# Convolution-phase row copies for the scatter, a deeper output-network pipeline, fewer staged chunks and an earlier-phase wait before the prefetch

A Trainium2 kernel in raw Bass, reviewed for correctness before it was run.

## The reference

~~~python
import numpy as np
import jax
import jax.numpy as jnp
def _softmax(x, axis=-1):
    return jax.nn.softmax(x, axis=axis)
def _gelu(x):
    return jax.nn.gelu(x, approximate=True)
def _silu(x):
    return jax.nn.silu(x)
def _sigmoid(x):
    return jax.nn.sigmoid(x)
def _layernorm(x, axis=-1, eps=1e-05):
    m = jnp.mean(x, axis=axis, keepdims=True)
    v = jnp.var(x, axis=axis, keepdims=True)
    return (x - m) / jnp.sqrt(v + eps)
def _scatter_add(tgt, idx, src, axis=0):
    return tgt.at[idx].add(src)
def _segment_sum(src, seg, n):
    return jax.ops.segment_sum(src, seg, n)
kernel_name = 'mk_gnn_preln_d2_gnn_r64_a2e471'
def setup_inputs(seed: int=0):
    np.random.seed(seed)
    _w = jnp.asarray
    def _rec_inputs():
        import jax
        import jax.numpy as jnp
        _gk = jax.random.key(seed)
        x = -0.0003713 + 1 * jax.random.normal(jax.random.fold_in(_gk, 1), (100000, 128), jnp.float32)
        src = jax.random.randint(jax.random.fold_in(_gk, 2), (50000,), 0, 100000, jnp.int32)
        dst = jax.random.randint(jax.random.fold_in(_gk, 3), (50000,), 0, 100000, jnp.int32)
        _o = jnp.argsort(dst, stable=True)
        src = src[_o]
        dst = dst[_o]
        edge_attr_20 = jax.random.uniform(jax.random.fold_in(_gk, 12), (50000, 20), jnp.float32, 0.0, 1)
        edge_weight = jax.random.uniform(jax.random.fold_in(_gk, 13), (50000,), jnp.float32, 0.0, 0.999998)
        return (x, src, dst, edge_attr_20, edge_weight)
    x, src, dst, edge_attr_20, edge_weight = _rec_inputs()
    def _L0_gnn_setup():
        import jax, jax.numpy as jnp
        import numpy as np
        N_NODES = 100000
        N_EDGES = 25000
        IN_DIM = 128
        HEADS = 4
        OUT_C = 32
        NEG_SLOPE = 0.2
        key = jax.random.key(seed)
        ks = jax.random.split(key, 8)
        x = jax.random.normal(ks[0], (N_NODES, IN_DIM), dtype=jnp.float32)
        s = float(np.sqrt(2.0 / (IN_DIM + HEADS * OUT_C)))
        W_l = jax.random.normal(ks[1], (IN_DIM, HEADS * OUT_C), dtype=jnp.float32) * s
        b_l = jnp.zeros((HEADS * OUT_C,), dtype=jnp.float32)
        W_r = jax.random.normal(ks[2], (IN_DIM, HEADS * OUT_C), dtype=jnp.float32) * s
        b_r = jnp.zeros((HEADS * OUT_C,), dtype=jnp.float32)
        att = jax.random.normal(ks[3], (HEADS, OUT_C), dtype=jnp.float32) * float(np.sqrt(2.0 / (HEADS + OUT_C)))
        bias = jnp.zeros((HEADS * OUT_C,), dtype=jnp.float32)
        src = jax.random.randint(ks[4], (N_EDGES,), 0, N_NODES, dtype=jnp.int64)
        dst = jax.random.randint(ks[5], (N_EDGES,), 0, N_NODES, dtype=jnp.int64)
        dst = jnp.where(dst == src, (dst + 1) % N_NODES, dst)
        return {'x': x, 'W_l': W_l, 'b_l': b_l, 'W_r': W_r, 'b_r': b_r, 'att': att, 'bias': bias, 'src': src, 'dst': dst}
    _L0_gnn_all = _L0_gnn_setup()
    _L0_gnn_in = {k: v for k, v in _L0_gnn_all.items() if k in ('W_l', 'b_l', 'W_r', 'b_r', 'att', 'bias')}
    del _L0_gnn_all
    def _L1_gnn_setup():
        import jax, jax.numpy as jnp
        import numpy as np
        LOG2 = float(np.log(2.0))
        def shifted_softplus(x):
            return jax.nn.softplus(x) - LOG2
        key = jax.random.key(seed)
        ks = jax.random.split(key, 12)
        n_atoms, n_edges = (20000, 10000)
        n_atom_basis, n_rbf, n_filters = (128, 20, 128)
        s = lambda fan_in: 1.0 / np.sqrt(fan_in)
        return {'x': jax.random.normal(ks[0], (n_atoms, n_atom_basis), jnp.float32), 'f_ij': jax.random.uniform(ks[1], (n_edges, n_rbf), jnp.float32), 'rcut_ij': jax.random.uniform(ks[2], (n_edges,), jnp.float32), 'idx_i': jnp.sort(jax.random.randint(ks[3], (n_edges,), 0, n_atoms)), 'idx_j': jax.random.randint(ks[4], (n_edges,), 0, n_atoms), 'W_in2f': jax.random.normal(ks[5], (n_atom_basis, n_filters), jnp.float32) * s(n_atom_basis), 'Wf1': jax.random.normal(ks[6], (n_rbf, n_filters), jnp.float32) * s(n_rbf), 'bf1': jnp.zeros((n_filters,), jnp.float32), 'Wf2': jax.random.normal(ks[7], (n_filters, n_filters), jnp.float32) * s(n_filters), 'bf2': jnp.zeros((n_filters,), jnp.float32), 'Wo1': jax.random.normal(ks[8], (n_filters, n_atom_basis), jnp.float32) * s(n_filters), 'bo1': jnp.zeros((n_atom_basis,), jnp.float32), 'Wo2': jax.random.normal(ks[9], (n_atom_basis, n_atom_basis), jnp.float32) * s(n_atom_basis), 'bo2': jnp.zeros((n_atom_basis,), jnp.float32)}
    _L1_gnn_all = _L1_gnn_setup()
    _L1_gnn_in = {k: v for k, v in _L1_gnn_all.items() if k in ('W_in2f', 'Wf1', 'bf1', 'Wf2', 'bf2', 'Wo1', 'bo1', 'Wo2', 'bo2')}
    del _L1_gnn_all
    return {'x': x, 'src': src, 'dst': dst, 'edge_attr_20': edge_attr_20, 'edge_weight': edge_weight, 'L0_gnn_W_l': _L0_gnn_in['W_l'], 'L0_gnn_b_l': _L0_gnn_in['b_l'], 'L0_gnn_W_r': _L0_gnn_in['W_r'], 'L0_gnn_b_r': _L0_gnn_in['b_r'], 'L0_gnn_att': _L0_gnn_in['att'], 'L0_gnn_bias': _L0_gnn_in['bias'], 'L1_gnn_W_in2f': _L1_gnn_in['W_in2f'], 'L1_gnn_Wf1': _L1_gnn_in['Wf1'], 'L1_gnn_bf1': _L1_gnn_in['bf1'], 'L1_gnn_Wf2': _L1_gnn_in['Wf2'], 'L1_gnn_bf2': _L1_gnn_in['bf2'], 'L1_gnn_Wo1': _L1_gnn_in['Wo1'], 'L1_gnn_bo1': _L1_gnn_in['bo1'], 'L1_gnn_Wo2': _L1_gnn_in['Wo2'], 'L1_gnn_bo2': _L1_gnn_in['bo2']}
def reference(x, src, dst, edge_attr_20, edge_weight, L0_gnn_W_l, L0_gnn_b_l, L0_gnn_W_r, L0_gnn_b_r, L0_gnn_att, L0_gnn_bias, L1_gnn_W_in2f, L1_gnn_Wf1, L1_gnn_bf1, L1_gnn_Wf2, L1_gnn_bf2, L1_gnn_Wo1, L1_gnn_bo1, L1_gnn_Wo2, L1_gnn_bo2):
    import jax
    import jax.numpy as jnp
    def _L0_gnn_ref(x, W_l, b_l, W_r, b_r, att, bias, src, dst):
        import jax, jax.numpy as jnp
        import numpy as np
        N_NODES = 100000
        N_EDGES = 25000
        IN_DIM = 128
        HEADS = 4
        OUT_C = 32
        NEG_SLOPE = 0.2
        N = x.shape[0]
        H, C = att.shape
        x_l = (x @ W_l + b_l).reshape(N, H, C)
        x_r = (x @ W_r + b_r).reshape(N, H, C)
        loop = jnp.arange(N, dtype=src.dtype)
        s = jnp.concatenate([src, loop])
        d = jnp.concatenate([dst, loop])
        m = x_l[s] + x_r[d]
        m = jnp.where(m >= 0, m, NEG_SLOPE * m)
        e = jnp.einsum('ehc,hc->eh', m, att)
        seg_max = jax.ops.segment_max(e, d, num_segments=N)
        e = jnp.exp(e - seg_max[d])
        denom = jax.ops.segment_sum(e, d, num_segments=N)
        alpha = e / denom[d]
        out = jax.ops.segment_sum(alpha[:, :, None] * x_l[s], d, num_segments=N)
        return out.reshape(N, H * C) + bias
    def _L1_gnn_ref(x, f_ij, rcut_ij, idx_i, idx_j, W_in2f, Wf1, bf1, Wf2, bf2, Wo1, bo1, Wo2, bo2):
        import jax, jax.numpy as jnp
        import numpy as np
        LOG2 = float(np.log(2.0))
        def shifted_softplus(x):
            return jax.nn.softplus(x) - LOG2
        n_atoms = x.shape[0]
        h = x @ W_in2f
        Wij = shifted_softplus(f_ij @ Wf1 + bf1) @ Wf2 + bf2
        Wij = Wij * rcut_ij[:, None]
        msg = h[idx_j] * Wij
        agg = jax.ops.segment_sum(msg, idx_i, num_segments=n_atoms)
        out = shifted_softplus(agg @ Wo1 + bo1) @ Wo2 + bo2
        return out
    h = jnp.maximum(_layernorm(x, axis=-1), 0.0)
    x = x + _L0_gnn_ref(h, L0_gnn_W_l, L0_gnn_b_l, L0_gnn_W_r, L0_gnn_b_r, L0_gnn_att, L0_gnn_bias, src, dst)
    h = jnp.maximum(_layernorm(x, axis=-1), 0.0)
    x = x + _L1_gnn_ref(h, edge_attr_20, edge_weight, src, dst, L1_gnn_W_in2f, L1_gnn_Wf1, L1_gnn_bf1, L1_gnn_Wf2, L1_gnn_bf2, L1_gnn_Wo1, L1_gnn_bo1, L1_gnn_Wo2, L1_gnn_bo2)
    return x
_drawn_inputs = setup_inputs
def setup_inputs(seed=0):
    import zlib
    import numpy as np
    out = dict(_drawn_inputs(seed))
    spreads = {'L0_gnn_b_l': (0.0, 0.1),
     'L0_gnn_b_r': (0.0, 0.8),
     'L0_gnn_bias': (0.0, 0.1),
     'L1_gnn_bf1': (0.0, 0.8),
     'L1_gnn_bf2': (0.0, 0.62),
     'L1_gnn_bo1': (0.0, 0.1),
     'L1_gnn_bo2': (0.0, 0.1)}
    factors = {'edge_attr_20': 3.116, 'edge_weight': 2.974}
    for name, (base, spread) in spreads.items():
        noise = np.random.default_rng([zlib.crc32(name.encode()), seed]).standard_normal(out[name].shape)
        drawn = base * np.exp(spread * noise) if base else spread * noise
        out[name] = jnp.asarray(drawn.astype(out[name].dtype))
    for name, factor in factors.items():
        out[name] = (out[name] * factor).astype(out[name].dtype)
    return out
~~~

## The kernel before

This version passed the check below.

Parts that the change does not touch are left out, as marked.

~~~python
from contextlib import ExitStack
import concourse.bass as bass
from concourse import mybir
P = 128
F = 128
HEADS = 4
HC = F // HEADS
TILES = 4
C = TILES * P
J = 16
GROUP = J * P
QUADS = J // 4
J_ACT = J - 2
RX = 4
RN = 2
EPS = 1e-5
SLOPE = 0.2
SKIP = 1 << 20
PRE = 8
EARLY = (2, 2)
DEPTH = 24
GSEM = 4
STAGED = 12
ALU = mybir.AluOpType
ACT = mybir.ActivationFunctionType
F32 = mybir.dt.float32
BF16 = mybir.dt.bfloat16
I32 = mybir.dt.int32
def turn(k, u):
    return k + u // 2 + 1
def gnn(nc, x, src, dst, edge_attr, edge_weight, W_l, b_l, W_r, b_r, att, bias,
        W_in, Wf1, bf1, Wf2, bf2, Wo1, bo1, Wo2, bo2, out):
    N = x.shape[0]
    E = src.shape[0]
    RBF = edge_attr.shape[1]
    NC = -(-E // C)
    NC += NC % 2
    NG = -(-N // GROUP)
    FULL = E // C
    REST = E - FULL * C
    assert NG == NC // 2
    assert REST and NC == FULL + 1 and NC < P and NC >= 6 and NG >= 4
    x1_dram = nc.dram_tensor("x1_dram", (N, F), F32).ap()
    x1_end_dram = nc.dram_tensor("x1_end_dram", (NC, P, TILES * F), F32).ap()
    sum_dram = nc.dram_tensor("sum_dram", (N + C, F), F32).ap()
    goes_dram = nc.dram_tensor("goes_dram", (NC, C), BF16).ap()
    src_dram = nc.dram_tensor("src_dram", (NC, C), F32).ap()
    keep_dram = nc.dram_tensor("keep_dram", (NC + 1, C), BF16).ap()
    weight_dram = nc.dram_tensor("weight_dram", (NC, C), F32).ap()
    attr_dram = nc.dram_tensor("attr_dram", (NC * C, RBF), F32).ap()
    stage_dram = nc.dram_tensor("stage_dram", (STAGED, 2, P, TILES * F), F32).ap()
    with ExitStack() as ctx:
        def sb(name, shape, dt=F32):
            return ctx.enter_context(nc.sbuf_tensor(name, shape, dt))
        def two(name, shape, dt=F32):
            return [sb(f"{name}{i}", shape, dt) for i in range(2)]
        def sem(name):
            return ctx.enter_context(nc.semaphore(name))
        def sems(name, n=2):
            return [sem(f"{name}{i}") for i in range(n)]
        bank = [ctx.enter_context(nc.psum_tensor(f"bank{i}", [P, 512], F32)) for i in range(8)]
# ... lines 62 to 99 left out
        with ExitStack() as place:
            def at(name, shape, dt=F32):
                return place.enter_context(nc.sbuf_tensor(name, shape, dt))
# ... lines 103 to 127 left out
        with ExitStack() as place:
            def at(name, shape, dt=F32):
                return place.enter_context(nc.sbuf_tensor(name, shape, dt))
# ... lines 131 to 143 left out
            bo1_all = at("bo1_all", [P, P])
            bo2_all = at("bo2_all", [P, F])
            heads = at("heads", [P, F])
        with ExitStack() as place:
            def at2(name, shape, dt=F32):
                return [at(f"{name}{i}", shape, dt) for i in range(2)]
            b_x = at2("b_x", [P, TILES * F])
            b_fa = at2("b_fa", [P, TILES * 32])
            b_goes = at2("b_goes", [P, C], BF16)
            b_w = at2("b_w", [P, C])
            b_src = at2("b_src", [P, C])
            b_y = at2("b_y", [P, TILES * F])
            b_n = at("b_n", [P, TILES * F])
            b_h = at("b_h", [P, C])
            b_f = at("b_f", [P, P])
            b_abs = at("b_abs", [P, C])
            b_exp = at("b_exp", [P, C])
            b_ln = at("b_ln", [P, C])
            b_s1 = at("b_s1", [P, C])
            b_end = at2("b_end", [P, TILES])
            b_fill = at2("b_fill", [P, C])
            b_t = at("b_t", [P, C])
            b_msg = at("b_msg", [P, C])
            b_rows = at2("b_rows", [P, 3, TILES * F], BF16)
            b_rest = at("b_rest", [P, TILES * F])
            b_same = at2("b_same", [P, TILES, C], BF16)
            b_before = at("b_before", [P, TILES * P], BF16)
            b_sum = at2("b_sum", [P, TILES * F])
            b_dup = at("b_dup", [P, TILES])
            b_at = at2("b_at", [P, TILES], I32)
            b_col = at2("b_col", [P, 2 * TILES])
        with ExitStack() as place:
            f_abs_out = at2("f_abs_out", [P, 512])
            f_exp_out = at2("f_exp_out", [P, 512])
            f_ln_out = at2("f_ln_out", [P, 512])
            f_ssp_out = at2("f_ssp_out", [P, 512])
            f_sums = d_n + [at(f"f_sums{i}", [P, J * F]) for i in range(RX - RN)]
        a_xs = [sb(f"a_xs{i}", [P, TILES * F]) for i in range(DEPTH)]
        a_xd = [sb(f"a_xd{i}", [P, TILES * F]) for i in range(DEPTH - 4 * (PRE - RX))]
        with ExitStack() as place:
            f_pre = [place.enter_context(nc.sbuf_tensor(f"f_pre{i}", [P, J * F], F32)) for i in range(PRE - RX)] + d_x
        a_xd += [sb(f"a_xd{i}", [P, TILES * F]) for i in range(len(a_xd), DEPTH)]
        load_first = sem("load_first"); load_const = sem("load_const"); pool_setup = sem("pool_setup")
        load_raw = sem("load_raw"); load_weight = sem("load_weight")
        pool_step = sem("pool_step"); sync_step = sem("sync_step")
        setup = sem("setup")
        weights_ready = sem("weights_ready")
        keep_ready = sem("keep_ready"); index_turned = sem("index_turned")
# ... lines 192 to 207 left out
        score_mm = sem("score_mm"); run_carry = sem("run_carry"); run_scan = sem("run_scan")
        score_dif = sem("score_dif"); abs_dif = sem("abs_dif")
        exp_down = sem("exp_down"); exp_abs = sem("exp_abs"); exp_up = sem("exp_up")
        decay = sem("decay"); weighted = sem("weighted"); den_scan = sem("den_scan"); sum_scan = sem("sum_scan")
        den_log = sem("den_log"); den_rec = sem("den_rec")
        att_out = sem("att_out"); out_turned = sem("out_turned")
        x1_ready = sem("x1_ready")
        b_x_ld = sems("b_x_ld"); b_fa_ld = sems("b_fa_ld"); b_goes_ld = sems("b_goes_ld"); b_w_ld = sems("b_w_ld")
        b_src_ld = sems("b_src_ld"); sidx_ld = sems("sidx_ld"); b_col_ld = sems("b_col_ld")
        x1_scattered = sems("x1_scattered"); added = sems("added")
        ones_set = sem("ones_set"); b_six = sem("b_six"); b_sumdif = sem("b_sumdif"); b_sq = sem("b_sq")
        b_var = sem("b_var"); b_logv = sem("b_logv"); b_rstd = sem("b_rstd"); b_shift = sem("b_shift")
        b_norm = sem("b_norm"); b_y_ready = sem("b_y_ready")
        b_fa_turned = sem("b_fa_turned"); b_f_ready = sem("b_f_ready"); b_z1 = sem("b_z1")
        b_abs_done = sem("b_abs_done"); b_exp_done = sem("b_exp_done"); b_ln_done = sem("b_ln_done")
        b_s1_ready = sem("b_s1_ready"); b_turned = sem("b_turned"); b_h_ready = sem("b_h_ready")
        b_hf = sem("b_hf"); b_filter = sem("b_filter"); b_masked = sem("b_masked")
        b_fill_ready = sem("b_fill_ready"); b_t_ready = sem("b_t_ready"); b_msg_ready = sem("b_msg_ready")
        b_msg_turned = sem("b_msg_turned"); b_part1 = sem("b_part1"); b_rest1 = sem("b_rest1"); b_part2 = sem("b_part2"); b_part3 = sem("b_part3"); b_same_ready = sem("b_same_ready")
        b_before_ready = sem("b_before_ready"); b_count = sem("b_count"); b_dup_ready = sem("b_dup_ready")
        b_at_ready = sem("b_at_ready"); b_summed = sem("b_summed"); b_sum_ready = sem("b_sum_ready")
        f_x1_ld = sems("f_x1_ld", RX); f_sum_ld = sems("f_sum_ld", RX); out_stored = sems("out_stored", RN)
        f_turned = sem("f_turned"); f_abs = sem("f_abs")
        f_exp = sem("f_exp"); f_ln = sem("f_ln"); f_s = sem("f_s"); f_y = sem("f_y"); f_out = sem("f_out")
        N_FIRST = 7
        N_CONST = 8
        N_RAW = 9
        in_slot = [len(range(i, NG, RN)) for i in range(RN)]
        HALF = NC // 2
        bound = N - 1
        ROUNDS = (NG - 1 - RX) // RX
        BATCH = PRE // RX
        assert J == 4 * TILES and PRE % RX == 0 and PRE + RX < ROUNDS * RX
        def early(s):
            return EARLY[s] * F
        def late(s):
            return 16 * (TILES - EARLY[1 - s])
        def node_rows(a, g):
            start = g * GROUP if not isinstance(g, int) or g < NG - 1 else N - GROUP
            return a[bass.ds(start, GROUP), :].rearrange("(p j) f -> p (j f)", p=P)
        block = ctx.enter_context(nc.Block())
        @block.sync
        def _(sp):
# ... lines 251 to 255 left out
            const(wl[:, :], W_l, load_first)
            const(wo2[:, :], Wo2, load_first)
            const(cols[:, 5:6], bo1.rearrange("(f o) -> f o", o=1), load_first)
            for n, a in enumerate((b_l, bias, bo2)):
# ... lines 260 to 291 left out
            def step_a(t):
# ... lines 293 to 299 left out
                if 3 <= t < NC + 3:
                    sp.wait_ge(x1_ready, t - 2)
                    if t >= 5:
                        sp.wait_ge(end_stored[1 - s], 16 * ((t - 5) // 2 + 1))
                    sp.sem_inc(sync_step, 1)
                    sp.dma_start(x1_end_dram[t - 3:t - 2, :, :].rearrange("o p f -> (o p) f"),
                                 a_xo[(t - 3) % 4][:, :]).then_inc(end_stored[1 - s], 16)
                if t % 2 and t < NC:
                    clear(t // 2)
                if t + DEPTH - 4 in staged:
                    g = t + DEPTH - 4
                    i = staged.index(g)
                    if i:
                        sp.wait_ge(stage_loaded, 32 * i)
                        sp.sem_inc(sync_step, 1)
                    for sent in (norm_src, norm_dst, x1_ready):
                        sp.wait_ge(sent, g - DEPTH + 1)
                        sp.sem_inc(sync_step, 1)
                    sp.dma_start(a_xs[g % DEPTH][:, :], stage_dram[i, 0, :, :]).then_inc(stage_loaded, 16)
                    sp.dma_start(a_xd[g % DEPTH][:, :], stage_dram[i, 1, :, :]).then_inc(stage_loaded, 16)
            for i in range(RN):
                sp.wait_ge(x1_stored[i], 16 * in_slot[i])
                sp.sem_inc(sync_step, 1)
            sp.wait_ge(stage_stored, 32 * STAGED)
            sp.sem_inc(sync_step, 1)
            for t in range(NC + 3):
                step_a(t)
            for s in range(2):
                sp.wait_ge(end_stored[s], 16 * HALF)
                sp.wait_ge(early_scattered[s], 16 * EARLY[s] * HALF)
            sp.wait_ge(index_ready, 4)
            def load_rows_b(k, u, t0):
                s = u % 2
                t = 2 * k + u
                if t0 >= 2:
                    sp.wait_ge(b_y_ready, t - 1)
                    sp.sem_inc(sync_step, 1)
                    sp.wait_ge(b_masked, t - 1)
                    sp.sem_inc(sync_step, 1)
                    sp.wait_ge(x1_scattered[s], late(s) * turn(k, u - 2))
                    sp.sem_inc(sync_step, 1)
                sp.dma_start(b_x[s][:, :], x1_end_dram[bass.ds(NC - 1 - t, 1), :, :].rearrange("o p f -> (o p) f")).then_inc(b_x_ld[s], 16)
                sp.dma_start(b_end[s][:, :], ends[:, bass.ds(TILES * (NC - 1 - t), TILES)]).then_inc(b_x_ld[s], 16)
                sp.dma_start(sidx[s][:, :], index[:, bass.ds(12 * (NC - 1 - t) + 8, 4)]).then_inc(sidx_ld[s], 16)
                if t0 >= 2:
                    sp.wait_ge(b_fa_turned, t - 1)
                    sp.sem_inc(sync_step, 1)
                sp.dma_start(b_fa[s][:, :].rearrange("p (j r) -> p j r", j=TILES)[:, :, 0:RBF],
                             attr_dram[bass.ds((NC - 1 - t) * C, C), :].rearrange("(j p) r -> p j r", p=P)).then_inc(b_fa_ld[s], 16)
            def step_b(k, u, t0, ahead=True):
                s = u % 2
                t = 2 * k + u
                if ahead:
                    load_rows_b(k, u + 1, t0 + 1)
                if t0 >= 2:
                    sp.wait_ge(b_msg_ready, t - 1)
                    sp.sem_inc(sync_step, 1)
                sp.dma_start(b_goes[s][:, :], goes_dram[bass.ds(NC - 1 - t, 1), :].broadcast_to([P, C])).then_inc(b_goes_ld[s], 16)
                sp.dma_start(b_w[s][:, :], weight_dram[bass.ds(NC - 1 - t, 1), :].broadcast_to([P, C])).then_inc(b_w_ld[s], 16)
                if t0 >= 2:
                    sp.wait_ge(b_at_ready, t - 1)
                    sp.sem_inc(sync_step, 1)
                sp.dma_start(b_src[s][:, :], src_dram[bass.ds(NC - 1 - t, 1), :].broadcast_to([P, C])).then_inc(b_src_ld[s], 16)
                sp.dma_start(b_col[s][:, :], columns[:, bass.ds(8 * (NC - 1 - t), 8)]).then_inc(b_col_ld[s], 16)
# ... lines 364 to 371 left out
            for s in range(2):
                sp.wait_ge(x1_scattered[s], late(s) * HALF)
            def load_sums(g, slot):
                sp.dma_start(f_sums[slot][:, :], node_rows(sum_dram, g)).then_inc(f_sum_ld[slot], 16)
            def load_x1(g, slot):
                sp.dma_start(d_x[slot][:, :], node_rows(x1_dram, g)).then_inc(f_x1_ld[slot], 16)
            def step_f(g, slot, more=True):
                if more or g + RX < NG:
                    sp.wait_ge(f_turned, QUADS * g + QUADS)
                    load_sums(g + RX, slot)
                if not isinstance(g, int) or PRE <= g + RX - 1 < NG:
                    load_x1(g + RX - 1, (slot - 1) % RX)
                sp.wait_ge(f_out, QUADS * g + QUADS)
                sp.dma_start(node_rows(out, g), d_x1[slot % RN][:, :]).then_inc(out_stored[slot % RN], 16)
            for g in range(PRE):
                sp.dma_start(f_pre[g][:, :], node_rows(x1_dram, g)).then_inc(f_x1_ld[g // BATCH], 16)
            for s in range(2):
                sp.wait_ge(added[s], 64 * HALF)
            for g in range(RX):
                load_sums(g, g)
            for g in range(PRE):
                step_f(g, g % RX)
            with sp.Fori(PRE // RX, ROUNDS) as m:
                for i in range(RX):
                    step_f(m * RX + i, i)
            for g in range(ROUNDS * RX, NG):
                if g == NG - 1:
# ... lines 399 to 403 left out
        def _(pool):
# ... lines 405 to 413 left out
            def by_chunk(i, r0, r1, a):
                pool.dma_start(raw[r0:r1, i, :], a.rearrange("(r c) -> r c", c=C)).then_inc(load_raw, 16)
            def part(i, r, c0, a):
                pool.dma_start(raw[r:r + 1, i, c0:c0 + a.shape[0]], a.rearrange("(o c) -> o c", o=1)).then_inc(load_raw, 16)
            by_chunk(0, 0, FULL, src[0:FULL * C])
            part(0, FULL, 0, src[FULL * C:E])
# ... lines 420 to 456 left out
            def gather_src(t, h):
# ... lines 458 to 464 left out
                for j in (2 * h, 2 * h + 1):
                    pool.indirect_dma_start(a_xs[t % DEPTH][:, j * F:(j + 1) * F], None, x, column(t, j)).then_inc(gathered[t % GSEM], 16)
            def gather_dst(t, h):
                if h == 0 and t >= DEPTH:
# ... lines 469 to 472 left out
                for j in (2 * h, 2 * h + 1):
                    pool.indirect_dma_start(a_xd[t % DEPTH][:, j * F:(j + 1) * F], None, x, column(t, TILES + j)).then_inc(gathered[t % GSEM], 16)
            def early_scatters(t):
                s = t % 2
# ... lines 477 to 483 left out
            def gather_stage(i, j):
# ... lines 485 to 488 left out
                for rows, n in ((a_xs, 0), (a_xd, TILES)):
                    pool.indirect_dma_start(rows[slot][:, j * F:(j + 1) * F], None, x, column(staged[i], n + j)).then_inc(stage_gathered[i % 2], 16)
                if j == TILES - 1 and i >= 1:
                    store_stage(i - 1)
            def store_stage(i):
                pool.wait_ge(stage_gathered[i % 2], 128 * (i // 2 + 1))
                if i >= 1:
                    pool.wait_ge(stage_stored, 32 * i)
                pool.sem_inc(pool_step, 1)
                for n, rows in enumerate((a_xs, a_xd)):
                    pool.dma_start(stage_dram[i, n, :, :], rows[DEPTH - 1 - i % 2][:, :]).then_inc(stage_stored, 16)
            ahead = [(gather_stage, i, j) for i in range(STAGED) for j in range(TILES)]
            ahead += [(gather, t, h) for t in range(DEPTH) for gather in (gather_src, gather_dst) for h in range(2)]
            for n, (gather, t, h) in enumerate(ahead):
                group = RX + 1 + n * (NG - RX - 3) // len(ahead)
                if n == 0 or group != RX + 1 + (n - 1) * (NG - RX - 3) // len(ahead):
                    pool.wait_ge(d_x1_ready, QUADS * group)
                    pool.sem_inc(pool_step, 1)
                if n == TILES * STAGED:
                    store_stage(STAGED - 1)
                    pool.wait_ge(stage_stored, 32 * STAGED)
                    pool.sem_inc(pool_step, 1)
                gather(t, h)
            for i in range(RN):
                pool.wait_ge(x1_stored[i], 16 * in_slot[i])
                pool.sem_inc(pool_step, 1)
            rest = [(gather, t, h) for t in range(DEPTH, NC) if t not in staged for gather in (gather_src, gather_dst) for h in range(2)]
            done = 0
            for t in range(NC):
                early_scatters(t)
                until = min(len(rest), -(-len(rest) * (t + 1) // (NC - 8)))
                for gather, g, h in rest[done:until]:
                    gather(g, h)
                done = max(done, until)
            pool.wait_ge(cleared, 16 * NG)
            def scatters(k, u):
                s = u % 2
                pool.wait_ge(sidx_ld[s], 16 * turn(k, u))
                pool.wait_ge(b_x_ld[s], 32 * turn(k, u))
                pool.sem_inc(pool_step, 1)
                for j in range(EARLY[1 - s], TILES):
                    pool.indirect_dma_start(x1_dram, bass.IndirectOffsetOnAxis(ap=sidx[s][:, j:j + 1], axis=0),
                                            b_x[s][:, j * F:(j + 1) * F], None,
                                            bounds_check=bound, oob_is_err=False).then_inc(x1_scattered[s], 16)
            def adds(k, u, first=False):
                s = u % 2
                pool.wait_ge(b_at_ready, 2 * k + u + 1)
                pool.wait_ge(b_sum_ready, 2 * k + u + 1)
                if not first:
                    pool.wait_ge(added[1 - s], 64 * turn(k, u - 1))
                pool.sem_inc(pool_step, 1)
                for j in range(TILES):
                    pool.indirect_dma_start(sum_dram, bass.IndirectOffsetOnAxis(ap=b_at[s][:, j:j + 1], axis=0),
                                            b_sum[s][:, j * F:(j + 1) * F], None, compute_op=ALU.add).then_inc(added[s], 16)
            for u in range(4):
                scatters(0, u)
# ... lines 545 to 571 left out
        ONE = slice(0, 1)
        @block.vector
        def _(dve):
# ... lines 575 to 579 left out
            def output_bias():
                dve.wait_ge(load_first, 16 * N_FIRST)
                dve.wait_ge(pool_setup, 2)
                dve.tensor_scalar(bo1_all[:, :], ident[:, :], 0.0, cols[:, 5:6], ALU.mult, ALU.add)
                dve.tensor_scalar(cols[:, 6:7], cols[:, 5:6], -1.0, None, ALU.mult).then_inc(weights_ready, 1)
                dve.wait_ge(index_turned, 1)
                for j in range(TILES):
# ... lines 587 to 611 left out
            def edge_weights():
# ... lines 613 to 622 left out
                dve.tensor_scalar(neg_att[:, :], heads[:, :], cols[:, 0:1], -1.0, ALU.mult, ALU.mult)
                dve.tensor_tensor(cols[:, 3:4], cols[:, 1:2], cols[:, 2:3], ALU.add).then_inc(weights_ready, 1)
            def index_columns():
                dve.wait_ge(index_turned, 4)
# ... lines 627 to 793 left out
            def sums_b(k, u, t0):
                s = u % 2
                dve.wait_ge(b_x_ld[s], 32 * turn(k, u))
                if t0 >= 2:
                    dve.wait_ge(b_norm, 2 * k + u - 1)
                dve.tensor_tensor(b_y[s][:, :], b_x[s][:, :], bo_row[:, :], ALU.subtract).then_inc(b_y_ready, 1)
                dve.wait_ge(b_y_ready, 2 * k + u + 1)
                for j in range(TILES):
                    last = dve.bn_stats(stat_e[s]["six"][:, j, :], b_y[s][:, j * F:(j + 1) * F])
# ... lines 803 to 813 left out
            def step_b(k, u, t0, ahead=True, front=True, mid=True, back=True):
# ... lines 815 to 817 left out
                if mid:
                    dve.wait_ge(b_hf, t)
                    dve.wait_ge(b_goes_ld[o], 16 * turn(k, u - 1))
                    dve.tensor_tensor_scan(b_fill[o][:, ::-1], b_goes[o][:, ::-1], bank[3][:, ::-1],
                                           0.0 if t0 == 1 else b_fill[s][:, 0:1], ALU.mult, ALU.add).then_inc(b_fill_ready, 1)
                    dve.wait_ge(b_filter, t)
                    dve.wait_ge(b_w_ld[o], 16 * turn(k, u - 1))
                    dve.scalar_tensor_tensor(out=b_t[:, :], in0=bank[4][:, :], scalar=cols[:, 4:5], in1=b_w[o][:, :],
                                             op0=ALU.add, op1=ALU.mult).then_inc(b_t_ready, 1)
# ... lines 827 to 842 left out
                if back:
# ... lines 844 to 847 left out
                    if t0 >= 4:
                        dve.wait_ge(added[s], 64 * turn(k, u - 4))
                    dve.tensor_tensor(b_at[s][:, :], b_dup[:, :], b_col[s][:, 0:TILES], ALU.add).then_inc(b_at_ready, 1)
                if mid:
                    dve.wait_ge(b_src_ld[o], 16 * turn(k, u - 1))
                    dve.wait_ge(b_col_ld[o], 16 * turn(k, u - 1))
                    if t0 >= 3:
                        dve.wait_ge(b_summed, t - 2)
                    for j in range(TILES):
                        last = dve.tensor_scalar(b_same[o][:, j, :], b_src[o][:, :], b_col[o][:, j:j + 1], None, ALU.is_equal)
                    last.then_inc(b_same_ready, 1)
                    dve.wait_ge(b_part2, t)
# ... lines 860 to 868 left out
            mask_b(0, 0)
            for u in range(4):
                step_b(0, u, u, mid=u >= 1, back=u >= 2)
            with dve.Fori(2, HALF - 1) as k:
                for u in range(2):
                    step_b(k, u, 4 + u)
            step_b(HALF - 1, 0, 4)
            step_b(HALF - 1, 1, 5, ahead=False)
            step_b(HALF, 0, 4, ahead=False, front=False)
            step_b(HALF, 1, 5, ahead=False, front=False, mid=False)
            def f_ssp(c, q, c0):
                dve.wait_ge(f_ln, c + 1)
                if c0 >= 2:
                    dve.wait_ge(f_y, c - 1)
                dve.scalar_tensor_tensor(out=f_ssp_out[q % 2][:, :], in0=bank[q][:, :], scalar=cols[:, 6:7],
                                         in1=f_ln_out[q % 2][:, :], op0=ALU.max, op1=ALU.add).then_inc(f_s, 1)
            def f_rows(c, q, slot, m, c0):
                rows = d_x[slot]
                dve.wait_ge(f_y, c + 1)
                if isinstance(c, int) and c < QUADS * PRE:
                    rows = f_pre[c // QUADS]
                    if c % (QUADS * BATCH) == 0:
                        dve.wait_ge(f_x1_ld[c // (QUADS * BATCH)], 16 * BATCH)
                elif q == 0:
                    dve.wait_ge(f_x1_ld[slot], 16 * BATCH + 16 * (m + 1 - PRE // RX))
                if q == 0 and c0 >= QUADS * RN:
                    dve.wait_ge(out_stored[slot % RN], 16 * (RX // RN * m + slot // RN))
                dve.tensor_tensor(d_x1[slot % RN][:, q * 512:(q + 1) * 512], bank[4 + q][:, :],
                                  rows[:, q * 512:(q + 1) * 512], ALU.add).then_inc(f_out, 1)
            def f_group(g, slot, m, g0):
                for q in range(QUADS):
                    f_ssp(QUADS * g + q, q, QUADS * g0 + q)
                    if q >= 2:
                        f_rows(QUADS * g + q - 2, q - 2, slot, m, QUADS * g0 + q - 2)
                    elif g0:
                        f_rows(QUADS * g + q - 2, QUADS + q - 2, (slot - 1) % RX, m if slot else m - 1, QUADS * g0 + q - 2)
            for g in range(PRE + RX):
                f_group(g, g % RX, g // RX, g)
            with dve.Fori(1 + PRE // RX, 1 + ROUNDS) as m:
                for i in range(RX):
                    f_group(m * RX + i, i, m, RX)
            for g in range((1 + ROUNDS) * RX, NG):
                f_group(g, g % RX, g // RX, g)
            for n in (2, 1):
                f_rows(QUADS * NG - n, QUADS - n, (NG - 1) % RX, (NG - 1) // RX, QUADS * NG - n)
        @block.scalar
        def _(act):
            act.preload_act_table_set("natural_log_exp_and_others")
            def step_d(g, slot, front=True, back=True, ahead=True):
                if front:
                    act.wait_ge(d_shift, g + 1)
                    if not (isinstance(g, int) and g < RN):
                        act.wait_ge(d_turned, QUADS * (g - 1))
                for q in range(QUADS):
                    if back:
                        c = QUADS * (g - 1) + q
# ... lines 925 to 961 left out
            def step_a(t):
# ... lines 963 to 979 left out
                if front:
                    act.wait_ge(self_mm, t + 1)
                    if t >= 1:
                        act.wait_ge(score_mm, t)
                    act.activation(a_us[:, :], bank[2][:, :], ACT.Relu, bias=cols[:, 3:4]).then_inc(self_relu, 1)
                if ahead and t % 2:
                    inverse_deviation(act, stat_e[(t + 1) // 2 % 2], 4 * TILES, var, log_var, rstd, (t + 1) // 2 + 1)
                if front:
                    act.wait_ge(v_mm, t + 1)
                    act.activation(a_nv[s][:, :], bank[3][:, :], ACT.Copy).then_inc(v_copied, 1)
                if ahead:
                    norms_src(t + 1)
# ... lines 992 to 1004 left out
            for t in range(NC + 1):
                step_a(t)
            def softplus(z, ab, ex, ln, z_done, abs_done, exp_done, ln_done, count, bias=0.0, between=lambda: None):
                act.wait_ge(z_done, count)
                act.activation(ab[:, :], z[:, :], ACT.Abs, bias=bias).then_inc(abs_done, 1)
                between()
                act.wait_ge(abs_done, count)
                act.activation(ex[:, :], ab[:, :], ACT.Exp, scale=-1.0).then_inc(exp_done, 1)
                act.wait_ge(exp_done, count)
                act.activation(ln[:, :], ex[:, :], ACT.Ln, scale=0.5, bias=0.5).then_inc(ln_done, 1)
            def norms_b(k, u, t0):
                s = u % 2
                t = 2 * k + u
                st = stat_e[s]
                act.wait_ge(b_shift, t + 1)
                if t0 >= 1:
                    act.wait_ge(b_turned, t)
                for j in range(TILES):
                    last = act.activation(b_n[:, j * F:(j + 1) * F], b_y[s][:, j * F:(j + 1) * F], ACT.Relu,
                                          scale=st["sq"][:, j:j + 1], bias=st["shift"][:, j:j + 1])
                last.then_inc(b_norm, 1)
            def step_b(k, u, t0, ahead=True, front=True, mid=True, back=True):
                s = u % 2
                o = 1 - s
                t = 2 * k + u
                if front:
                    act.wait_ge(b_fa_turned, t + 1)
                    if t0 >= 1:
                        act.wait_ge(b_z1, t)
                    act.activation(b_f[:, :], bank[0][:, 0:P], ACT.Copy).then_inc(b_f_ready, 1)
                    act.wait_ge(b_turned, t + 1)
                    if t0 >= 1:
                        act.wait_ge(b_hf, t)
                    act.activation(b_h[:, :], bank[2][:, :], ACT.Copy).then_inc(b_h_ready, 1)
                    if t0 >= 1:
                        act.wait_ge(b_s1_ready, t)
                    softplus(bank[1], b_abs, b_exp, b_ln, b_z1, b_abs_done, b_exp_done, b_ln_done, t + 1)
                if mid:
                    act.wait_ge(b_msg_turned, t)
                    if t0 >= 3:
                        act.wait_ge(b_summed, t - 2)
                    act.activation(b_rows[o][:, 0, :], bank[5][:, :], ACT.Copy).then_inc(b_part1, 1)
                if ahead:
                    inverse_deviation(act, stat_e[o], TILES, b_var, b_logv, b_rstd, t + 2)
                if mid:
                    act.wait_ge(b_rest1, t)
                    act.activation(b_rows[o][:, 1, :], b_rest[:, :], ACT.Copy).then_inc(b_part2, 1)
                if back:
                    act.wait_ge(b_summed, t - 1)
                    if t0 >= 4:
                        act.wait_ge(added[s], 64 * turn(k, u - 4))
                    act.activation(b_sum[s][:, :], bank[6][:, :], ACT.Copy).then_inc(b_sum_ready, 1)
                if ahead:
                    norms_b(k, u + 1, t0 + 1)
# ... lines 1059 to 1070 left out
            def f_abs_of(c, q):
                act.wait_ge(f_turned, c + 1)
                act.activation(f_abs_out[q % 2][:, :], bank[q][:, :], ACT.Abs, bias=cols[:, 5:6]).then_inc(f_abs, 1)
            def f_network(c, q, c0, ahead=True):
                act.wait_ge(f_abs, c + 1)
                act.activation(f_exp_out[q % 2][:, :], f_abs_out[q % 2][:, :], ACT.Exp, scale=-1.0).then_inc(f_exp, 1)
# ... lines 1077 to 1091 left out
        def _(pe):
# ... lines 1093 to 1098 left out
            def output_bias():
                pe.wait_ge(weights_ready, 1)
                pe.matmul(bank[7][:, 0:F], bo1_all[:, :], wo2[:, :], start=True, stop=True).then_inc(index_turned, 1)
                pe.wait_ge(parts, 1)
            def turn_lists():
# ... lines 1104 to 1190 left out
            def step_b(k, u, t0, front=True, mid=True, back=True):
                s = u % 2
                t = 2 * k + u
                if front:
                    pe.wait_ge(b_fa_ld[s], 16 * turn(k, u))
                    if t0 >= 1:
                        pe.wait_ge(b_f_ready, t)
                    pe.transpose(bank[0][:, 0:P], b_fa[s][:, :], ident[:, :]).then_inc(b_fa_turned, 1)
                    pe.wait_ge(b_norm, t + 1)
                    if t0 >= 1:
                        pe.wait_ge(b_h_ready, t)
# ... lines 1202 to 1220 left out
                if back:
# ... lines 1222 to 1230 left out
                    if t0 >= 3:
                        pe.wait_ge(b_sum_ready, t - 2)
                    for i in range(TILES):
                        for j in range(TILES):
# ... lines 1235 to 1252 left out
            step_b(HALF, 1, 5, front=False, mid=False)
            def f_turn(c, q, slot, m, c0):
                if q == 0:
                    pe.wait_ge(f_sum_ld[slot], 16 * (m + 1))
                if c0 >= 4:
                    pe.wait_ge(f_s, c - 3)
                turn_tiles(bank[q], f_sums[slot][:, q * 512:(q + 1) * 512]).then_inc(f_turned, 1)
            def f_second(c, q, c0):
                if c0 >= 4:
                    pe.wait_ge(f_out, c - 3)
                pe.wait_ge(f_s, c + 1)
                for j in range(TILES):
                    last = pe.matmul(bank[4 + q][:, j * F:(j + 1) * F], f_ssp_out[q % 2][:, j * P:(j + 1) * P], wo2[:, :],
                                     start=True, stop=True)
                last.then_inc(f_y, 1)
            def f_group(g, slot, m, g0):
                for q in range(QUADS):
                    c, c0 = QUADS * g + q, QUADS * g0 + q
                    f_turn(c, q, slot, m, c0)
                    if c0 >= 2:
                        f_second(c - 2, (q - 2) % QUADS, c0 - 2)
            for g in range(RX):
                f_group(g, g, 0, g)
            with pe.Fori(1, 1 + ROUNDS) as m:
                for i in range(RX):
                    f_group(m * RX + i, i, m, RX)
            for g in range((1 + ROUNDS) * RX, NG):
                f_group(g, g % RX, g // RX, g)
            c = QUADS * NG
            for n in (2, 1):
                f_second(c - n, QUADS - n, c - n)
_INS = ['x', 'src', 'dst', 'edge_attr_20', 'edge_weight', 'L0_gnn_W_l', 'L0_gnn_b_l', 'L0_gnn_W_r', 'L0_gnn_b_r',
        'L0_gnn_att', 'L0_gnn_bias', 'L1_gnn_W_in2f', 'L1_gnn_Wf1', 'L1_gnn_bf1', 'L1_gnn_Wf2', 'L1_gnn_bf2',
        'L1_gnn_Wo1', 'L1_gnn_bo1', 'L1_gnn_Wo2', 'L1_gnn_bo2']
def kernel(**inputs):
    import numpy as _np
    import concourse.bacc as _bacc
    from concourse import mybir as _mybir
    from concourse.bass_utils import run_bass_kernel_spmd as _run
    nc = _bacc.Bacc("TRN2", target_bir_lowering=False, num_devices=1)
    arrays, args = {}, []
    for name in _INS:
        a = _np.ascontiguousarray(inputs[name])
        arrays[f"in_{name}"] = a
        args.append(nc.dram_tensor(f"in_{name}", a.shape, _mybir.dt.from_np(a.dtype), kind="ExternalInput").ap())
    out = nc.dram_tensor("out", inputs['x'].shape, _mybir.dt.float32, kind="ExternalOutput").ap()
# ... lines 1299 to 1302 left out
~~~

## The change

The change shortens how long the row buffer of the second phase is held. The scalar engine copies the late half of `b_x` into a new pair `b_xo`, the scatters send from that copy, and the next rows can be loaded without waiting for the scatter. In the final phase `f_ssp_out` grows from two buffers to four, and the second matmul and residual add trail by three quarters of a group instead of two. Fewer chunks are staged through DRAM. A wait on `b_sum_ready` is placed before the `f_pre` loads because the phases share SBUF.

~~~diff
--- before.py
+++ after.py
@@ -19,9 +19,9 @@
 PRE = 8
 EARLY = (2, 2)
 DEPTH = 24
 GSEM = 4
-STAGED = 12
+STAGED = 3
 ALU = mybir.AluOpType
 ACT = mybir.ActivationFunctionType
 F32 = mybir.dt.float32
 BF16 = mybir.dt.bfloat16
@@ -152,8 +152,9 @@
             b_goes = at2("b_goes", [P, C], BF16)
             b_w = at2("b_w", [P, C])
             b_src = at2("b_src", [P, C])
             b_y = at2("b_y", [P, TILES * F])
+            b_xo = at2("b_xo", [P, TILES * F])
             b_n = at("b_n", [P, TILES * F])
             b_h = at("b_h", [P, C])
             b_f = at("b_f", [P, P])
             b_abs = at("b_abs", [P, C])
@@ -175,9 +176,9 @@
         with ExitStack() as place:
             f_abs_out = at2("f_abs_out", [P, 512])
             f_exp_out = at2("f_exp_out", [P, 512])
             f_ln_out = at2("f_ln_out", [P, 512])
-            f_ssp_out = at2("f_ssp_out", [P, 512])
+            f_ssp_out = [at(f"f_ssp_out{i}", [P, 512]) for i in range(QUADS)]
             f_sums = d_n + [at(f"f_sums{i}", [P, J * F]) for i in range(RX - RN)]
         a_xs = [sb(f"a_xs{i}", [P, TILES * F]) for i in range(DEPTH)]
         a_xd = [sb(f"a_xd{i}", [P, TILES * F]) for i in range(DEPTH - 4 * (PRE - RX))]
         with ExitStack() as place:
@@ -216,9 +217,9 @@
         b_src_ld = sems("b_src_ld"); sidx_ld = sems("sidx_ld"); b_col_ld = sems("b_col_ld")
         x1_scattered = sems("x1_scattered"); added = sems("added")
         ones_set = sem("ones_set"); b_six = sem("b_six"); b_sumdif = sem("b_sumdif"); b_sq = sem("b_sq")
         b_var = sem("b_var"); b_logv = sem("b_logv"); b_rstd = sem("b_rstd"); b_shift = sem("b_shift")
-        b_norm = sem("b_norm"); b_y_ready = sem("b_y_ready")
+        b_norm = sem("b_norm"); b_y_ready = sem("b_y_ready"); b_xo_ready = sem("b_xo_ready")
         b_fa_turned = sem("b_fa_turned"); b_f_ready = sem("b_f_ready"); b_z1 = sem("b_z1")
         b_abs_done = sem("b_abs_done"); b_exp_done = sem("b_exp_done"); b_ln_done = sem("b_ln_done")
         b_s1_ready = sem("b_s1_ready"); b_turned = sem("b_turned"); b_h_ready = sem("b_h_ready")
         b_hf = sem("b_hf"); b_filter = sem("b_filter"); b_masked = sem("b_masked")
@@ -335,12 +336,15 @@
                     sp.wait_ge(b_y_ready, t - 1)
                     sp.sem_inc(sync_step, 1)
                     sp.wait_ge(b_masked, t - 1)
                     sp.sem_inc(sync_step, 1)
-                    sp.wait_ge(x1_scattered[s], late(s) * turn(k, u - 2))
+                    sp.wait_ge(b_xo_ready, t - 1)
                     sp.sem_inc(sync_step, 1)
                 sp.dma_start(b_x[s][:, :], x1_end_dram[bass.ds(NC - 1 - t, 1), :, :].rearrange("o p f -> (o p) f")).then_inc(b_x_ld[s], 16)
                 sp.dma_start(b_end[s][:, :], ends[:, bass.ds(TILES * (NC - 1 - t), TILES)]).then_inc(b_x_ld[s], 16)
+                if t0 >= 2:
+                    sp.wait_ge(x1_scattered[s], late(s) * turn(k, u - 2))
+                    sp.sem_inc(sync_step, 1)
                 sp.dma_start(sidx[s][:, :], index[:, bass.ds(12 * (NC - 1 - t) + 8, 4)]).then_inc(sidx_ld[s], 16)
                 if t0 >= 2:
                     sp.wait_ge(b_fa_turned, t - 1)
                     sp.sem_inc(sync_step, 1)
@@ -382,8 +386,9 @@
                 if not isinstance(g, int) or PRE <= g + RX - 1 < NG:
                     load_x1(g + RX - 1, (slot - 1) % RX)
                 sp.wait_ge(f_out, QUADS * g + QUADS)
                 sp.dma_start(node_rows(out, g), d_x1[slot % RN][:, :]).then_inc(out_stored[slot % RN], 16)
+            sp.wait_ge(b_sum_ready, NC)
             for g in range(PRE):
                 sp.dma_start(f_pre[g][:, :], node_rows(x1_dram, g)).then_inc(f_x1_ld[g // BATCH], 16)
             for s in range(2):
                 sp.wait_ge(added[s], 64 * HALF)
@@ -523,13 +528,13 @@
             pool.wait_ge(cleared, 16 * NG)
             def scatters(k, u):
                 s = u % 2
                 pool.wait_ge(sidx_ld[s], 16 * turn(k, u))
-                pool.wait_ge(b_x_ld[s], 32 * turn(k, u))
+                pool.wait_ge(b_xo_ready, 2 * k + u + 1)
                 pool.sem_inc(pool_step, 1)
                 for j in range(EARLY[1 - s], TILES):
                     pool.indirect_dma_start(x1_dram, bass.IndirectOffsetOnAxis(ap=sidx[s][:, j:j + 1], axis=0),
-                                            b_x[s][:, j * F:(j + 1) * F], None,
+                                            b_xo[s][:, j * F:(j + 1) * F], None,
                                             bounds_check=bound, oob_is_err=False).then_inc(x1_scattered[s], 16)
             def adds(k, u, first=False):
                 s = u % 2
                 pool.wait_ge(b_at_ready, 2 * k + u + 1)
@@ -877,11 +882,11 @@
             step_b(HALF, 0, 4, ahead=False, front=False)
             step_b(HALF, 1, 5, ahead=False, front=False, mid=False)
             def f_ssp(c, q, c0):
                 dve.wait_ge(f_ln, c + 1)
-                if c0 >= 2:
-                    dve.wait_ge(f_y, c - 1)
-                dve.scalar_tensor_tensor(out=f_ssp_out[q % 2][:, :], in0=bank[q][:, :], scalar=cols[:, 6:7],
+                if c0 >= QUADS:
+                    dve.wait_ge(f_y, c - 3)
+                dve.scalar_tensor_tensor(out=f_ssp_out[q][:, :], in0=bank[q][:, :], scalar=cols[:, 6:7],
                                          in1=f_ln_out[q % 2][:, :], op0=ALU.max, op1=ALU.add).then_inc(f_s, 1)
             def f_rows(c, q, slot, m, c0):
                 rows = d_x[slot]
                 dve.wait_ge(f_y, c + 1)
@@ -897,20 +902,20 @@
                                   rows[:, q * 512:(q + 1) * 512], ALU.add).then_inc(f_out, 1)
             def f_group(g, slot, m, g0):
                 for q in range(QUADS):
                     f_ssp(QUADS * g + q, q, QUADS * g0 + q)
-                    if q >= 2:
-                        f_rows(QUADS * g + q - 2, q - 2, slot, m, QUADS * g0 + q - 2)
+                    if q >= 3:
+                        f_rows(QUADS * g + q - 3, q - 3, slot, m, QUADS * g0 + q - 3)
                     elif g0:
-                        f_rows(QUADS * g + q - 2, QUADS + q - 2, (slot - 1) % RX, m if slot else m - 1, QUADS * g0 + q - 2)
+                        f_rows(QUADS * g + q - 3, QUADS + q - 3, (slot - 1) % RX, m if slot else m - 1, QUADS * g0 + q - 3)
             for g in range(PRE + RX):
                 f_group(g, g % RX, g // RX, g)
             with dve.Fori(1 + PRE // RX, 1 + ROUNDS) as m:
                 for i in range(RX):
                     f_group(m * RX + i, i, m, RX)
             for g in range((1 + ROUNDS) * RX, NG):
                 f_group(g, g % RX, g // RX, g)
-            for n in (2, 1):
+            for n in (3, 2, 1):
                 f_rows(QUADS * NG - n, QUADS - n, (NG - 1) % RX, (NG - 1) // RX, QUADS * NG - n)
         @block.scalar
         def _(act):
             act.preload_act_table_set("natural_log_exp_and_others")
@@ -1015,8 +1020,12 @@
             def norms_b(k, u, t0):
                 s = u % 2
                 t = 2 * k + u
                 st = stat_e[s]
+                act.wait_ge(b_x_ld[s], 32 * turn(k, u))
+                if t0 >= 2:
+                    act.wait_ge(x1_scattered[s], late(s) * turn(k, u - 2))
+                act.activation(b_xo[s][:, early(1 - s):], b_x[s][:, early(1 - s):], ACT.Copy).then_inc(b_xo_ready, 1)
                 act.wait_ge(b_shift, t + 1)
                 if t0 >= 1:
                     act.wait_ge(b_turned, t)
                 for j in range(TILES):
@@ -1261,26 +1270,26 @@
                 if c0 >= 4:
                     pe.wait_ge(f_out, c - 3)
                 pe.wait_ge(f_s, c + 1)
                 for j in range(TILES):
-                    last = pe.matmul(bank[4 + q][:, j * F:(j + 1) * F], f_ssp_out[q % 2][:, j * P:(j + 1) * P], wo2[:, :],
+                    last = pe.matmul(bank[4 + q][:, j * F:(j + 1) * F], f_ssp_out[q][:, j * P:(j + 1) * P], wo2[:, :],
                                      start=True, stop=True)
                 last.then_inc(f_y, 1)
             def f_group(g, slot, m, g0):
                 for q in range(QUADS):
                     c, c0 = QUADS * g + q, QUADS * g0 + q
                     f_turn(c, q, slot, m, c0)
-                    if c0 >= 2:
-                        f_second(c - 2, (q - 2) % QUADS, c0 - 2)
+                    if c0 >= 3:
+                        f_second(c - 3, (q - 3) % QUADS, c0 - 3)
             for g in range(RX):
                 f_group(g, g, 0, g)
             with pe.Fori(1, 1 + ROUNDS) as m:
                 for i in range(RX):
                     f_group(m * RX + i, i, m, RX)
             for g in range((1 + ROUNDS) * RX, NG):
                 f_group(g, g % RX, g // RX, g)
             c = QUADS * NG
-            for n in (2, 1):
+            for n in (3, 2, 1):
                 f_second(c - n, QUADS - n, c - n)
 _INS = ['x', 'src', 'dst', 'edge_attr_20', 'edge_weight', 'L0_gnn_W_l', 'L0_gnn_b_l', 'L0_gnn_W_r', 'L0_gnn_b_r',
         'L0_gnn_att', 'L0_gnn_bias', 'L1_gnn_W_in2f', 'L1_gnn_Wf1', 'L1_gnn_bf1', 'L1_gnn_Wf2', 'L1_gnn_bf2',
         'L1_gnn_Wo1', 'L1_gnn_bo1', 'L1_gnn_Wo2', 'L1_gnn_bo2']
~~~

## The check

The check is the build for the chip, then a run in the instruction-level simulator with its race detector on. The run must end, and the outputs must be finite and agree with the reference within bounds. The ways it can end:

A. it passes
B. a data race: two accesses to the same memory (SBUF, PSUM or DRAM) that nothing orders, a PSUM bank conflict among them
C. a semaphore race: a wait that different increments can meet, or an increment or clear that is not ordered with a wait and can change what the wait sees
D. deadlock or hang: instructions wait on each other for ever, whether the build finds the cycle, the simulator stops, or the run times out
E. NaN or inf turns up in an output or on the way
F. wrong values: finite, but they differ from the reference by more than the check allows
G. a read of memory that was never written or still holds another tile's data, or an access out of bounds
H. the build refuses the kernel: no space, an operand or instruction that the hardware rules do not allow, or a check of the builder such as low-precision accumulation
I. the chip stops the program with an error

## The review, before the run

**Overlaid SBUF, least trusted.** The `b_*` block, the `f_*` block and `a_xs`/`a_xd` all start at the same base, because each `place` stack is released before the next allocation.

`a_xs` takes 24 × 2048 = 49152 bytes per partition. The first `DEPTH - 4 * (PRE - RX)` = 8 tiles of `a_xd` take 16384. So `f_pre[0]` starts at base + 65536.

Adding up the `b_*` list in order with the new 4096 bytes of `b_xo`:
- `b_x` to `b_y` end at 19456, and `b_xo` ends at 23552.
- `b_n` to `b_s1` end at 36352, and `b_end` at about 36384.
- `b_fill`, `b_t`, `b_msg`, `b_rows`, `b_rest`, `b_same` and `b_before` end at about 61984.
- `b_sum[0]` ends at about 64032, and `b_sum[1]` at about 66080.
- `b_dup`, `b_at` and `b_col` end at about 66192.

Before the change the block ended near 62096, below `f_pre[0]`. Now the last 540 or so bytes of `b_sum[1]`, and all of `b_dup`, `b_at` and `b_col`, lie inside `f_pre[0]`. Tile `j = 3` of `b_sum[1]` begins at 65568, so it is wholly inside.

The guard is `sp.wait_ge(b_sum_ready, NC)`. It proves that the scalar engine wrote the last `b_sum`, not that the adds have read it. `adds(HALF - 1, 1)` waits for the same `b_sum_ready` value and then for `added[0]`. Only then does it issue four indirect DMAs that read `b_sum[1]` and the offsets `b_at[1]`.

SP's `sp.wait_ge(added[s], 64 * HALF)` still comes after the loop that loads `f_pre`. The scalar engine's last `b_sum` copy waited only for `64 * turn(HALF, -3)` = 64·(HALF−1) on `added[1]`, so the last add is not covered transitively. The DMA page of the Trainium skill makes the completion semaphore the ordering available to a kernel author. Here the add's semaphore is waited on too late.

The visible code also shows no order between the last vector write of `b_at` (`b_at_ready`) and this load. The prefetch write and the add's reads are unordered. If the load won, the add would use x1 floats as row offsets.

**`b_xo`.** The copy waits for `b_x_ld[s]` and for `x1_scattered[s]` of chunk t−2. It writes columns 256 to 511, exactly the tiles `range(EARLY[1 - s], TILES)` that are sent. `scatters` waits for `b_xo_ready` at t+1. Safe.

**`b_x` and `sidx` reuse.** SP waits for `b_y_ready`, `b_masked` and `b_xo_ready` at t−1 before reloading `b_x` and `b_end`. It waits for `x1_scattered` before `sidx`. Safe.

**Semaphores.** `b_xo_ready` is raised by one engine only, NC times. Both waits on `x1_scattered[s]` precede the next scatter, through `b_xo_ready` and `sidx_ld`. No early satisfaction.

**Deadlock, second phase.** Scatters 0 to 3 need `norms_b(3)`, which runs in scalar step 2 before any wait on `added`. No cycle in the visible code.

**Final phase.** `f_ssp(c)` reuses buffer `q` after `f_y` reaches c−3, which is the second matmul of chunk c−4. Bank `4 + q` waits for `f_out` at c−3. Bank `q` waits for `f_s` at c−3. The lag of three matches on PE and DVE, and both drain with `(3, 2, 1)`. The carried indices `QUADS + q - 3` give quarters 1, 2, 3 of the previous group. Safe.

**`f_*` over `b_*`.** This block ends at 36864, and `load_sums` comes after the `added` waits. Safe.

**STAGED = 3.** The visible counts scale: 128 per stage gathered, 32 per store, and a final wait for 96. `rest` grows to 71 chunks over 90 trips, and 24 chunks are already ahead, so gathers stay in front. Gathers into `a_xs[0]` now start at group 9 rather than 19. The setup code they overlay is not all visible, so a small doubt remains.

**Space, numerics.** The peak is still the 96 KiB of `a_xs` and `a_xd`. The copy is fp32, so no value changes.

Chances: A 7%, B 83%, C 1%, D 2%, E 1%, F 2%, G 3%, H 1%, I 0%.

Forecast: B.

## The result

The version failed with a data race.

~~~text
RaceCondition: Single-core race (core 0)
WRITE(f_pre0) without proper synchronization with prior op READ(b_dup) which is DVE instruction #5883, but this WRITE is only synchronized with DVE instructions through #5881. The current op is SDMA packets on HWDGE queue of SP (qSPDynamicHW) engines 0,1,2,3,4,5,6,7,8,9,10,11,12,13,14,15 (#1148 on engine 0).
Prior Instruction I-10341 : DVE TensorTensor wait:S[added1]>=3072 out=[dt.int32@b_at1_set:[[4, 128], [1, 4]]] in=[dt.float32@b_dup_set:[[4, 128], [1, 4]], dt.float32@b_col1_set:[[8, 128], [1, 4]]] op=AluOpType.add  update:S[b_at_ready]++1
Current Instruction I-1206 :  SP DMACopy wait:S[b_sum_ready]>=98 out=[dt.float32@f_pre0_set:[[2048, 128], [1, 2048]]] in=[dt.float32@x1_dram_set:[[2048, 128], [1, 2048]]] queue=qSPDynamicHW mode=Copy oob_is_err=True cce_op=AluOpType.bypass single_packet=False ant_dge_precooked=True  update:S[f_x1_ld0]+=16
~~~

## The repair

A later version passed the same check. Against the failing version:

~~~diff
--- before.py
+++ after.py
@@ -174,19 +174,19 @@
             b_at = at2("b_at", [P, TILES], I32)
             b_col = at2("b_col", [P, 2 * TILES])
         with ExitStack() as place:
             f_abs_out = at2("f_abs_out", [P, 512])
             f_exp_out = at2("f_exp_out", [P, 512])
             f_ln_out = at2("f_ln_out", [P, 512])
             f_ssp_out = [at(f"f_ssp_out{i}", [P, 512]) for i in range(QUADS)]
             f_sums = d_n + [at(f"f_sums{i}", [P, J * F]) for i in range(RX - RN)]
         a_xs = [sb(f"a_xs{i}", [P, TILES * F]) for i in range(DEPTH)]
-        a_xd = [sb(f"a_xd{i}", [P, TILES * F]) for i in range(DEPTH - 4 * (PRE - RX))]
+        a_xd = [sb(f"a_xd{i}", [P, TILES * F]) for i in range(DEPTH // 2)]
         with ExitStack() as place:
             f_pre = [place.enter_context(nc.sbuf_tensor(f"f_pre{i}", [P, J * F], F32)) for i in range(PRE - RX)] + d_x
         a_xd += [sb(f"a_xd{i}", [P, TILES * F]) for i in range(len(a_xd), DEPTH)]
         load_first = sem("load_first"); load_const = sem("load_const"); pool_setup = sem("pool_setup")
         load_raw = sem("load_raw"); load_weight = sem("load_weight")
         pool_step = sem("pool_step"); sync_step = sem("sync_step")
         setup = sem("setup")
         weights_ready = sem("weights_ready")
         keep_ready = sem("keep_ready"); index_turned = sem("index_turned")
~~~

## Why

**The overlap.** The `b_*` buffers and the run of `a_xs`, `a_xd` and `f_pre` start from one SBUF base, because each `place` stack is closed before the next allocation. In the failing version `f_pre[0]` starts after 24 tiles of `a_xs` and `DEPTH - 4 * (PRE - RX)` = 8 tiles of `a_xd`. That is 32 × 2048 = 65536 bytes per partition.

Without `b_xo` the `b_*` sizes add up to about 62096 bytes, so the block ended below `f_pre[0]`. The new line `b_xo = at2("b_xo", [P, TILES * F])` adds 4096 bytes and moves the end to about 66192. From then on `f_pre[0]` covers the last 544 bytes or so of `b_sum[1]`, and all of `b_dup`, `b_at` and `b_col`.

**The missing order.** SP starts the `f_pre` loads after `sp.wait_ge(b_sum_ready, NC)`. With E = 50000 and C = 512, NC is 98, which is the `b_sum_ready>=98` of the message. In the visible code only the scalar engine raises that semaphore, when it has written `b_sum`. It says nothing of the vector engine's last write of `b_at`.

That write is `dve.tensor_tensor(b_at[s][:, :], b_dup[:, :], b_col[s][:, 0:TILES], ALU.add)`. In the tool's text it waits for `S[added1]>=3072` and writes `b_at1`. With HALF = 49, `64 * turn(HALF, -3)` is 64 × 48 = 3072, so it belongs to `step_b(HALF, 1, 5, ...)`, the last chunk.

The scalar engine's last `b_sum` copy waits for the same `added` value, but in the visible code it does not wait for `b_at_ready`. Copy and add are therefore two separate followers of one event. SP's wait covers the vector engine through #5881, while this instruction is #5883.

**What else lay there.** By the code, the last `adds` also read `b_sum[1]` tile 3 and `b_at[1]` inside `f_pre[0]`, and SP waits for them only after the `f_pre` loop. The checker stopped at its first pair, so no run shows this second one.

**The repair.** One line changes. The first part of `a_xd` becomes `DEPTH // 2` = 12 tiles, so `f_pre[0]` starts at 36 × 2048 = 73728, above 66192. No `b_*` buffer shares bytes with `f_pre[0]` to `f_pre[3]` any longer, which removes the reported pair and the `adds` pair together. This is a cure: the memory is disjoint, and the prefetch still starts early. By this count `f_pre` now ends 8192 bytes beyond the last `a_xd` tile, and the build accepted that.

The `b_sum_ready` wait stays, but in the visible code it is no longer needed to protect `b_*` memory. `STAGED = 3`, the four `f_ssp_out` buffers and the lag of three are unchanged in the passing version and move neither the end of the `b_*` block nor the start of `f_pre`, so they have nothing to do with the failure.

Another way would be to move the two `added` waits above the `f_pre` loop. `adds` waits for `b_at_ready`, so that would order both pairs at the price of a later prefetch (not run).

**Not settled.** Alignment could shift the byte counts by a little. Vector instructions #5881 and #5882 cannot be named, since part of that step is left out. The report shows missing order, not that any byte actually went wrong.

## On a chip

It could do harm: nothing in the code shown holds the `f_pre` load back from the vector engine's read of `b_dup` or from the last scatter-adds, so x1 floats could replace row offsets or summands, and `adds` passes no `bounds_check`. This rests on the code and on the Trainium skill's architecture overview, which calls unsynchronised access by independent engines a real hazard. How often the load would win on a chip is not shown.

## The review in hindsight

The review was right, in letter and in place. The deciding step was adding up the `b_*` sizes with the new 4096 bytes and comparing the end, about 66192, with the start of `f_pre[0]` at 65536. The second step was asking what `b_sum_ready` proves: that `b_sum` was written, not that its neighbours were finished with.

It put the Pool adds' reads of `b_sum[1]` and `b_at[1]` first. The checker stopped at the vector engine. The review had that instruction too, in "no order between the last vector write of `b_at` (`b_at_ready`) and this load", though it named the write of `b_at` where the tool names the read of `b_dup`.

The small doubt left open about `STAGED = 3` is closed by the later version, which keeps that value and passes.

## What to carry to other kernels

When a buffer is added to one of several blocks laid over the same SBUF, add up the block again and compare its end with the start of every overlay that is written while the block is still in use. A wait that guards such an overlay must cover the last accesses, on every engine and queue, of every buffer under it, where nothing else orders them before the overlay is written; a semaphore raised by one engine for one buffer does not by itself speak for the buffers beside it. Where there is room, moving the overlay clear of the block removes this overlap without delaying the prefetch; what else uses the bytes at its new place has to be checked in the same way.
